# A change to a kernel

A Trainium2 kernel in raw Bass. Each change is traced through the code before it is run; then its result is given, and at the end why.

## The inputs

The reference program's inputs, by name, type and shape:

~~~text
x: float32 [16, 112, 256]
ctx_1024: float32 [16, 375, 256]
L0_xattn_w_q: float32 [256, 256]
L0_xattn_b_q: float32 [256]
L0_xattn_w_kv: float32 [256, 512]
L0_xattn_b_kv: float32 [512]
L0_xattn_w_out: float32 [256, 256]
L0_xattn_b_out: float32 [256]
L0_ffn_gW1: float32 [256, 256]
L0_ffn_gb1: float32 [256]
L0_ffn_gW2: float32 [8, 256]
L0_ffn_gb2: float32 [8]
L0_ffn_eW1: float32 [8, 1024, 256]
L0_ffn_eb1: float32 [8, 1024]
L0_ffn_eW2: float32 [8, 256, 1024]
L0_ffn_eb2: float32 [8, 256]
~~~

## The kernel

This version passes the check below. Parts that the changes do not touch are left out, as marked.

~~~python
from contextlib import ExitStack
import concourse.bass as bass
from concourse import mybir
F32 = mybir.dt.float32
F32R = mybir.dt.float32r
BF16 = mybir.dt.bfloat16
I32 = mybir.dt.int32
ALU = mybir.AluOpType
ACT = mybir.ActivationFunctionType
AX_X = mybir.AxisListType.X
P = 128
B, NQ, C = 16, 112, 256
# ... lines 13 to 17 left out
H, D = 16, 16
HH = H // 2
# ... lines 20 to 23 left out
ROOT_STEPS = 3
ROOTS = 3
ROOT_OPS = 1 + 4 * ROOT_STEPS
T = B * NQ
DFF, E = 1024, 8
EBW = E * (DFF + 256) // P
IT = C // P
OT = DFF // P
GB = 4
NG = B // GB
GW = GB * NQ
VW = 2 * D
PAIRS = NQ // 2
GRP = PAIRS // 4
CHUNKS = 4 * OT
HALVES = 16
# ... lines 40 to 46 left out
class Batch:
    def __init__(self, c, i=None):
        self.c, self.i = c, i
    def __add__(self, n):
        return Batch(self.c + n, self.i)
    @property
    def exists(self):
        return self.i is not None or 0 <= self.c < B
    def exists_from(self, first):
        return self.exists and (self.i is not None or self.c >= first)
    @property
    def slot(self):
        return self.c % 2
    def times(self, per, more=0, of=B):
        if self.i is None:
            return min(per * self.c + more, per * of)
        return self.i * (2 * per) + (per * self.c + more)
    def uses(self, per):
        if self.i is None:
            return per * (self.c // 2 + 1)
        return self.i * per + per * (self.c // 2 + 1)
# ... lines 68 to 77 left out
def need(eng, sem, value):
    if isinstance(value, int) and value <= 0:
        return
    eng.wait_ge(sem, value)
def build(nc, x, ctx_t, wq, wk, wv, wo, bo, gw1, small, gb2, w1, eb, w2, out):
    with ExitStack() as stack:
# ... lines 84 to 95 left out
            def take(self, name, shape, dt):
                t = nc.alloc_sbuf_tensor_at(name, shape, dt, offset=self.at)
                self.at += (size(shape, dt) + 63) // 64 * 64
                assert self.at <= self.end, (name, self.at, self.end)
                return t
# ... lines 101 to 110 left out
        bq_sb, bk_sb, bv_sb, gb1_sb = (small_sb[:, 2 * n:2 * n + 2] for n in range(4))
        gw2_sb = small_sb[:, 8:8 + 2 * E].rearrange("p (k e) -> p k e", k=2)
# ... lines 113 to 117 left out
        stats = keep.take("stats", [NQ, 6], F32)
        mean_var = keep.take("mean_var", [NQ, B, 2], F32)
# ... lines 120 to 124 left out
        rstd = keep.take("rstd", [NQ, B], F32)
        maxima = keep.take("maxima", [NQ, 2, H], F32)
        max_parts = keep.take("max_parts", [NQ, 2, 2, HH], BF16)
        recip = keep.take("recip", [NQ, H], F32)
# ... lines 129 to 131 left out
        at_split = lasting.at
        w_split = lasting.take("w_split", [P, 3, 8, P], BF16)
        w_rest = lasting.take("w_rest", [P, 8, P], F32)
        spread = lasting.take("spread", [P, NQ], BF16)
        spread_wide = lasting.take("spread_wide", [P, GRP, 4, 2, B], BF16)
        eb_ring = lasting.take("eb_ring", [P, DFF + C], BF16)
# ... lines 138 to 144 stand in the diff
        pre = Region(start, at_ffn)
        xq = pre.take("xq", [NQ, 2, GB, C], F32)
        xqt_high = pre.take("xqt_high", [P, 2, IT, GW], F32R)
        xqt_low = pre.take("xqt_low", [P, 2, IT, GW], F32R)
        q_f32 = pre.take("q_f32", [P, 2, GB, 2, NQ], F32)
        q_rest = pre.take("q_rest", [P, GB, 2, NQ], F32)
# ... lines 151 to 160 left out
        o_norm = front.take("o_norm", [NQ, H, D], F32)
        ot_high = front.take("ot_high", [P, 2, NQ], F32R)
        ot_low = front.take("ot_low", [P, 2, NQ], F32R)
        x_norm = front.take("x_norm", [NQ, C], F32)
        x_bias = front.take("x_bias", [NQ, C], F32)
        x_mid = front.take("x_mid", [NQ, 2, C], F32)
# ... lines 167 to 171 left out
        w_f32 = front.take("w_f32", [P, 5, IT, C], F32)
# ... lines 173 to 182 left out
        g_relu = gate.take("g_relu", [P, 2, GW], F32)
        h_sums = gate.take("h_sums", [P, 2, NG, NQ], F32)
# ... lines 185 to 190 left out
        WQ, WK, WV, WO, GW1 = range(5)
        k_dram = nc.dram_tensor("k_dram", [2, 3, D, H * KVP], BF16, kind="Internal").ap()
        q_dram = nc.dram_tensor("q_dram", [B, 3, D, H * NQ], BF16, kind="Internal").ap()
        xmid_dram = nc.dram_tensor("xmid_dram", [T, C], F32, kind="Internal").ap()
        eb_dram = nc.dram_tensor("eb_dram", [3, E, DFF + C], BF16, kind="Internal").ap()
        split_dram = nc.dram_tensor("split_dram", [CHUNKS, 3, P, 8 * P], BF16, kind="Internal").ap()
        banks = psum("banks", [P, 8, 512])
# ... lines 198 to 202 left out
        ps_o = banks[:, 6, :]
        ps_w = banks[:, 7, :]
# ... lines 205 to 215 left out
        root_set, eps_added, bits_halved, root_done = sem("root_set"), sem("eps_added"), sem("bits_halved"), sem("root_done")
# ... lines 217 to 230 left out
        o_copied, o_tr, recip_done, o_normed = sem("o_copied"), sem("o_tr"), sem("recip_done"), sem("o_normed")
        ot_mm, ot_high_done, ot_low_done, out_mm = (
            sem("ot_mm"), sem("ot_high_done"), sem("ot_low_done"), sem("out_mm"))
        xb_done, xmid_done, stat_done, aggr_done = (
            sem("xb_done"), sem("xmid_done"), sem("stat_done"), sem("aggr_done"))
        xn_done, xt_mm, xt_done = sem("xn_done"), sem("xt_mm"), sem("xt_done")
        xmid_stored = [sem("xmid_stored0"), sem("xmid_stored1")]
        eb_loaded, eb_cut, eb_zeroed, eb_ready = sem("eb_loaded"), sem("eb_cut"), sem("eb_zeroed"), sem("eb_ready")
        eb_stored = sem("eb_stored")
        g_mm, g_relu_done, g_part = sem("g_mm"), sem("g_relu_done"), sem("g_part")
        pick_set, g_gate_mm, g_t_done = sem("pick_set"), sem("g_gate_mm"), sem("g_t_done")
        part_done, wide_done = sem("part_done"), sem("wide_done")
        spread_mm, spread_done, pads_set = sem("spread_mm"), sem("spread_done"), sem("pads_set")
        y_loaded = sem("y_loaded")
        nat_loaded, turn_mm, turn_copied = sem("nat_loaded"), sem("turn_mm"), sem("turn_copied")
        ring_zeroed, turn_high = sem("ring_zeroed"), sem("turn_high")
        turn_rest, turn_mid, turn_low, turn_stored = sem("turn_rest"), sem("turn_mid"), sem("turn_low"), sem("turn_stored")
# ... lines 248 to 259 left out
        def queries_stored(eng, g):
            if g == 0:
# ... lines 262 to 268 stand in the diff
        ORDER += [("out", OT - 1, 0), ("out", OT - 1, 1)]
        OUTS_UPTO = [sum(kind == "out" for kind, _, _ in ORDER[:m]) for m in range(CHUNKS + 1)]
        SEVEN = (1, 3, 5, 7, 9, 11, 13)
        def on_dve(half):
            n, q = half // HALVES, half % HALVES
            if n == 0:
                return q in (1, 3, 6, 9, 11, 14)
            return q % 2 == 1 if first_half(n - 1) else q in SEVEN
        def dve_halves(half):
# ... lines 278 to 284 stand in the diff
            return 0 <= m < CHUNKS
        def hidden_before(n):
# ... lines 287 to 298 stand in the diff
                form(n + 1, 2 * k)
                form(n + 1, 2 * k + 1)
            def values(start, end):
                for g in range(start, end):
# ... lines 303 to 308 stand in the diff
                    values(2 * k - 2, 2 * k)
                    both(k)
# ... lines 311 to 342 left out
        def number_turn(m, w):
            if turns_alive(m):
                UNIT["turn", m, w] = len(TAKEN)
                TAKEN.append(("turn", 2 * m + w + 1))
        def number_hidden(i, u):
            number(("hidden", i, u), "dve")
        def number_value(n, g):
            if g in UNIT_FROM:
# ... lines 351 to 357 stand in the diff
            return UNIT["value", n, u]
        def hidden_unit(i, u):
            return UNIT["hidden", i, u]
        def turn_unit(m, w):
            return UNIT["turn", m, w]
        def unit_ready(eng, v):
            eng.wait_ge(unit_mm, sum(who != "turn" for who, count in TAKEN[:v + 1]))
        def unit_taken(eng, v):
            if v < 0:
                return
# ... lines 368 to 374 stand in the diff
            return 2 * (half % 3)
        def formed(bank):
            return banks[:, bank:bank + 2, 0:4 * NQ].rearrange("p t (r b) -> p b t r", r=4)
# ... lines 378 to 381 left out
        def _(sp):
            def load_x(g):
                sp.dma_start(x_all[:, GB * g:GB * g + GB, :],
                             x[GB * g:GB * g + GB].rearrange("b q c -> q b c")).then_inc(x_loaded[g], 16)
            def load_w(n, w):
                sp.dma_start(w_f32[:, n], w).then_inc(w_loaded[n], 16)
            def load_context(b):
# ... lines 389 to 393 left out
                sp.dma_start(c_raw[:, b.slot, :, 0:NKV], dram).then_inc(c_loaded[b.slot], 16)
            def load_queries(b, h):
# ... lines 396 to 403 left out
                cols = slice(h * HH * NQ, (h + 1) * HH * NQ)
                q = q_dram[b.times(1)] if b.i is None else q_dram[bass.ds(b.times(1), 1)].rearrange("a p d t -> (a p) d t")
                for row, part, reps in ((0, 0, 3), (3 * D, 1, 2), (5 * D, 2, 1)):
                    src = q[part:part + 1, :, cols].to_broadcast([reps, D, HH * NQ])
# ... lines 408 to 466 left out
            def step(s):
# ... lines 468 to 472 left out
                if (s + -2).exists:
                    b = s + -2
                    need(sp, xmid_done, b.times(1, 1))
                    dst = xmid_dram.rearrange("(b q) c -> b q c", q=NQ)
                    dst = dst[b.times(1)] if b.i is None else dst[bass.ds(b.times(1), 1)].rearrange("a q c -> (a q) c")
# ... lines 478 to 506 left out
                if s.i is None and s.c == TURN_STEP - 1:
                    load_natural(0)
                if s.i is None and s.c == TURN_STEP:
                    sp.wait_ge(eb_cut, 4)
                    sp.dma_start(eb_dram.rearrange("c e (k f) -> (e k) c f", f=EBW), eb_parts[:]).then_inc(eb_stored, 16)
                if s.i is None and s.c == TURN_STEP + 1:
                    store_split(0)
# ... lines 514 to 525 stand in the diff
                need(sp, turn_mm, 2 * m)
                kind, i, a = ORDER[m]
                for t in range(2):
                    cols = slice(P // 2 * t, P // 2 * t + P // 2)
                    if kind == "in":
                        src = w1.rearrange("(e s) p k n -> p e s k n", s=2)[:, :, i // 4, a,
                                                                           P * (i % 4):P * (i % 4) + P]
                        sp.dma_start(w_nat[:, t], src[:, :, cols]).then_inc(nat_loaded, 16)
                        continue
                    src = w2.rearrange("(e c) p k n -> p e c k n", c=OT // 2)[:, :, i // 2, i % 2, :]
                    for part in range(2):
                        half = src.rearrange("p e (j n) -> p e j n", j=2)[:, :, part, P * a:P * a + P]
                        sp.dma_start(w_nat[:, t].rearrange("p (e j) n -> p e j n", j=2)[:, :, part],
                                     half[:, :, cols]).then_inc(nat_loaded, 16)
            def store_split(m):
                if turns_alive(m):
                    sp.wait_ge(turn_low, m + 1)
                    sp.dma_start(split_dram[m].rearrange("c p f -> p c f"),
                                 w_split[:].rearrange("p c q i -> p c (q i)")).then_inc(turn_stored, 16)
            def load_ring(m, part):
                if turns_alive(m):
                    sp.wait_ge(turn_stored, 16 * (m + 1))
                    need(sp, form_mm, HALVES * (m - 1) + HALVES // 2 * (part + 1))
                    if m == 0:
                        sp.wait_ge(ring_zeroed, 1)
                    for n, piece in enumerate(PRODUCT_PARTS):
# ... lines 552 to 579 stand in the diff
                    for j in range(4):
                        for h in range(2):
                            at = 32 * j + B * h
                            sp.dma_start(outs[h, j][:, :, 0:P], y[at:at + B, :, 0:P]).then_inc(out_stored, 16)
            for u in range(UNITS):
                unit_taken(sp, value_unit(CHUNKS - 1, u))
                g, _ = groups(u)
                for j in range(4):
                    for h in range(2):
                        at = 32 * j + B * h
                        sp.dma_start(outs[h, j][:, g, P:C], y[at:at + B, g, P:C]).then_inc(out_stored, 16)
            sp.wait_ge(out_stored, 16 * 8 * (UNITS + 1))
        @block.gpsimd
        def _(pool):
# ... lines 594 to 658 left out
            def step(s):
# ... lines 660 to 666 left out
                if b.exists:
# ... lines 668 to 673 stand in the diff
                if b.exists_from(EARLY + 1):
                    context_low(b)
                if s.i is None and s.c == TURN_STEP - 1:
                    split_biases()
                if s.i is None and s.c == TURN_STEP:
                    pool.memset(ring[:].rearrange("p s i -> p (s i)").bitcast(F32), 0.0).then_inc(ring_zeroed, 1)
# ... lines 680 to 696 stand in the diff
                pool.tensor_tensor(eb_rest[:], eb_rest[:], eb_parts[:, 0], ALU.subtract).then_inc(eb_cut, 1)
                pool.wait_ge(eb_cut, 2)
# ... lines 699 to 723 stand in the diff
        @block.scalar
        def _(act):
            def weight_high(n):
                act.wait_ge(w_loaded[n], 16)
                act.activation(w_high[:, n], w_f32[:, n], ACT.Copy).then_inc(w_high_done, 1)
            def query_high(g):
                act.wait_ge(q_tr, g + 1)
                need(act, q_mm, 2 * (g - 1))
                act.activation(xqt_high[:, g % 2], ps_qt[g % 2][:, :, 0:GW], ACT.Copy).then_inc(q_xhigh, 1)
# ... lines 733 to 740 left out
            def context_high(b):
                need(act, c_loaded[b.slot], b.uses(16))
                need(act, v_mm, b.times(3, -3))
                act.activation(c_high[:, b.slot], c_raw[:, b.slot], ACT.Copy).then_inc(c_high_done, 1)
# ... lines 745 to 764 left out
            def value_evac(b, c, chunks):
                if b.exists:
# ... lines 767 to 771 left out
                    act.activation(v_ones[0:n, b.slot, c:c + chunks, :, 0:D],
                                   ps_w[0:n, 0:chunks * C].rearrange("p (c h d) -> p c h d", c=chunks, h=H), ACT.Copy)\
                        .then_inc(v_evac, 1)
            def max_copy(b, h):
                if b.exists:
                    need(act, max_tr, b.times(2, h + 1))
# ... lines 778 to 787 stand in the diff
                max_copy(Batch(0), 0)
# ... lines 789 to 810 left out
            def turned(m, w):
                if turns_alive(m):
                    act.wait_ge(turn_mm, 2 * m + w + 1)
                    need(act, turn_low, m)
                    act.activation(w_rest[:, 4 * w:4 * w + 4, :].rearrange("p q i -> p (q i)"),
                                   banks[:, turn_bank(m, w), :], ACT.Copy).then_inc(turn_copied, 1)
            def output_evac(b):
                need(act, pv_mm, b.times(4, 4))
                need(act, o_tr, b.times(1))
                act.activation(o_full[:], ps_o[:, 0:4 * NQ], ACT.Copy).then_inc(o_copied, 1)
            def tokens_evac(b):
                need(act, xt_mm, b.times(1, 1))
                at = b.times(1)
                dst = xt[:, :, :, 0:3:2, at:at + 1] if b.i is None else xt[:, :, :, 0:3:2, bass.ds(at, 1)]
                act.activation(dst.rearrange("p a r h s -> p a h (r s)"),
                               ps_xt.rearrange("p (a h r) -> p a h r", a=2, h=2), ACT.Copy).then_inc(xt_done, 1)
            def output_high(b):
                need(act, ot_mm, b.times(1, 1))
                act.activation(ot_high[:], ps_w[:, 0:2 * NQ].rearrange("p (a t) -> p a t", a=2), ACT.Copy)\
                    .then_inc(ot_high_done, 1)
            def last_steps(s):
# ... lines 832 to 849 stand in the diff
                if s.i is None and s.c >= B:
                    return last_steps(s)
                old, last, nxt, new = s + -2, s + -1, s + 1, s + 3
                exp(s, 0)
                max_copy(s, 1)
                if last.exists:
# ... lines 856 to 917 left out
            def taken_by_act(n, q):
# ... lines 919 to 924 left out
                if n == 0 and q == 0:
                    act.wait_ge(xmid_stored[0], 16 * B // 2)
                    act.wait_ge(xmid_stored[1], 16 * B // 2)
# ... lines 928 to 939 stand in the diff
                    unit_ready(act, v)
# ... lines 941 to 947 stand in the diff
        def _(dve):
            def halve_bits(start, end, aggregated, count):
                value, of = aggregated
                n = slice(start, end)
                dve.wait_ge(of, value)
                dve.tensor_scalar(half_var[:, n], mean_var[:, n, 1], EPS, 0.5, ALU.add, ALU.mult)\
                    .then_inc(eps_added, 1)
                dve.wait_ge(eps_added, count)
                dve.tensor_scalar(half_bits[:, n], half_var[:, n].bitcast(I32), 1, None,
                                  ALU.logical_shift_right).then_inc(bits_halved, 1)
            def query_stats(groups):
                for g in groups:
                    dve.wait_ge(x_loaded[g], 16)
                    for b in range(GB * g, GB * g + GB):
                        dve.bn_stats(q_stats[:, b, :], x_all[:, b, :]).then_inc(q_stat, 1)
                for b in range(GB * groups[0], GB * groups[-1] + GB):
                    dve.wait_ge(q_stat, b + 1)
                    dve.bn_aggr(mean_var[:, b, :], q_stats[:, b, :]).then_inc(q_aggr, 1)
# ... lines 966 to 984 left out
            def weight_low(n):
                dve.wait_ge(w_high_done, n + 1)
                dve.tensor_tensor(w_low[:, n], w_f32[:, n], w_high[:, n], ALU.subtract).then_inc(w_low_done[n], 1)
# ... lines 988 to 995 left out
            def max_first(b, h):
                if b.exists:
                    need(dve, max_red, b.times(8, 4 * h + 4))
                    need(dve, max_tr, b.times(2, h - 1))
                    dve.tensor_copy(max_parts[:, h, 0, :], maxima[:, b.slot, HH * h:HH * h + HH]).then_inc(m1_done, 1)
            def max_second(b, h):
                if b.exists:
                    need(dve, m1_done, b.times(2, h + 1))
# ... lines 1004 to 1038 stand in the diff
                max_second(nxt, 0)
# ... lines 1040 to 1070 stand in the diff
            query_stats([1])
            query_norm(0)
# ... lines 1073 to 1087 left out
            dve.tensor_copy(bv_wide[:], bv_sb.unsqueeze(2).to_broadcast([P, 2, NQ])).then_inc(bv_wide_done, 1)
            weight_low(WO)
            query_parts(2)
            reduce_max(Batch(0), 0)
            dve.wait_ge(bias_mm, 1)
# ... lines 1093 to 1100 stand in the diff
                    return
                dve.wait_ge(form_mm, half + 1)
                if n >= 2:
                    unit_ready(dve, value_unit(n - 2, UNITS - 1))
                if n == 0 and q == 1:
                    dve.wait_ge(xmid_stored[0], 16 * B // 2)
                    dve.wait_ge(xmid_stored[1], 16 * B // 2)
# ... lines 1108 to 1110 left out
            def add_value(n, g):
# ... lines 1112 to 1115 left out
                g, cols = groups(u)
                unit_ready(dve, v)
                kind, i, a = ORDER[n]
                if (kind, i, a, u) == ("out", 0, 0, 0):
                    dve.wait_ge(y_loaded, 16 * 8)
                dst = z[:, g, :] if kind == "in" else y[:, g, P * a:P * a + P]
                ps = banks[:, 6 + v % 2, 0:cols].rearrange("p (g o) -> p g o", o=P)
                dve.tensor_tensor(dst, ps, dst, ALU.add).then_inc(unit_dve, 1)
            def relu_hidden(i, u):
                v = hidden_unit(i, u)
                g, cols = groups(u)
# ... lines 1127 to 1132 left out
            dve.tensor_tensor(gate_rest[:], gate_t[:], gate_parts[:, 0], ALU.subtract).then_inc(part_done, 1)
            dve.wait_ge(part_done, 2)
            dve.tensor_copy(gate_parts[:, 1], gate_rest[:]).then_inc(part_done, 1)
            dve.wait_ge(part_done, 3)
# ... lines 1137 to 1143 stand in the diff
        def _(pe):
            pe.wait_ge(ident_set, 3)
            xqt, w_part = (xqt_high, xqt_low), (w_high, w_low)
            def query_transpose(g):
                pe.wait_ge(q_norm, GB * (g + 1))
# ... lines 1149 to 1154 left out
            def query_project(g, m):
                pe.wait_ge(q_xlow, g + 1)
                need(pe, q_evac, 2 * g + m - 1)
                three(pe, ps_q[:, m, 0:GW], lambda a, k: w_part[a][:, WQ, k, P * m:P * m + P],
                      lambda a, k: xqt[a][:, g % 2, k, :], IT).then_inc(q_mm, 1)
# ... lines 1160 to 1244 left out
            def output_back(b):
                if not b.exists:
                    return
                need(pe, o_normed, b.times(1, 1))
                need(pe, v_evac, b.times(2, 6))
                need(pe, xt_done, b.times(1))
                for k in range(IT):
                    last = pe.transpose(ps_w[:, k * NQ:(k + 1) * NQ],
                                        o_norm[:, HH * k:HH * k + HH, :].rearrange("p h d -> p (h d)"),
                                        ident[0:NQ, 0:NQ])
                last.then_inc(ot_mm, 1)
            def output_project(b):
# ... lines 1257 to 1260 left out
                three(pe, ps_w[0:NQ, 0:C], lambda a, k: ot[a][:, k, :], lambda a, k: w_part[a][:, WO, k, :], IT)\
                    .then_inc(out_mm, 1)
            def token_transpose(b):
                if not b.exists:
                    return
                need(pe, xn_done, b.times(1, 1))
                for k in range(IT):
# ... lines 1268 to 1282 stand in the diff
                max_scores(Batch(0), 3)
                value_project(Batch(1), 0)
# ... lines 1285 to 1322 left out
            def turn(m, w):
                if not turns_alive(m):
                    return
                if m == 0:
                    if w == 0:
                        pe.wait_ge(xmid_done, TURN_STEP)
                    else:
                        pe.wait_ge(turn_copied, 1)
# ... lines 1331 to 1336 stand in the diff
                    pe.wait_ge(nat_loaded, 16 * (2 * (m + 1) + 2 * OUTS_UPTO[m + 1]))
                bank = turn_bank(m, w)
                for k in range(4):
                    q = 4 * w + k
                    last = pe.transpose(banks[:, bank, P * k:P * k + P],
                                        w_nat[:].rearrange("p t e (o q) -> p (t e o) q", q=8)[:, :, q], ident[:])
                last.then_inc(turn_mm, 1)
            def last_steps(s):
                if s.c == B:
# ... lines 1346 to 1363 stand in the diff
                if s.i is None and s.c >= B:
                    return last_steps(s)
                old, last, nxt, new = s + -2, s + -1, s + 1, s + 3
# ... lines 1367 to 1372 left out
                if s.i is None and s.c == TURN_STEP + 1:
                    pe.wait_ge(turn_copied, 2)
# ... lines 1375 to 1378 left out
                scores(s, 1)
                if nxt.exists_from(1):
# ... lines 1381 to 1386 stand in the diff
                scores(s, 3)
                max_scores(nxt, 2)
# ... lines 1389 to 1403 left out
                if s.i is None and s.c == TURN_STEP:
                    turn(0, 0)
                scores(s, 9)
                weigh_values(s, 2)
# ... lines 1408 to 1413 stand in the diff
            query_transpose(0)
# ... lines 1415 to 1431 left out
            for m in range(2):
                key_project(Batch(1), m)
                max_scores(Batch(0), m)
                if m == 0:
                    pe.wait_ge(bv_wide_done, 1)
                    for k in range(IT):
                        last = pe.matmul(ps_o[0:NQ, 0:C], bv_wide[:, k, :], w_f32[:, WO, k, :],
# ... lines 1439 to 1441 left out
            pe.wait_ge(q_evac, 2 * NG)
# ... lines 1443 to 1455 stand in the diff
                last = pe.matmul(banks[:, 6, 0:NQ], pick[:, part].rearrange("e t f n -> e (t f n)"),
# ... lines 1457 to 1464 left out
            def form(n, q):
                if n >= CHUNKS:
                    return
                half = HALVES * n + q
                half_taken(half - 3)
                if n == 0 and q == 2:
                    pe.wait_ge(turn_copied, 2 * TURN_EARLY)
                if q % (HALVES // 2) == 0:
                    pe.wait_ge(ring_loaded[q // (HALVES // 2)], 16 * PRODUCTS * (n + 1))
                for r in range(4):
                    for t in range(2):
                        rows = slice(TILE * t, TILE * t + TILE)
                        last = pe.matmul(banks[:, form_bank(half) + t, NQ * r:NQ * r + NQ], ring[rows, 4 * q + r, :],
                                         spread[rows], start=True, stop=True)
                last.then_inc(form_mm, 1)
            def value(n, g):
# ... lines 1481 to 1501 left out
                if biased:
                    at = P * i if kind == "in" else DFF + P * a
# ... lines 1504 to 1518 left out
            def hidden(i, u):
# ... lines 1520 to 1522 left out
                g, _ = groups(u)
                for m, g in enumerate(range(g.start, g.stop)):
# ... lines 1525 to 1531 stand in the diff
def kernel(x, ctx_1024, L0_xattn_w_q, L0_xattn_b_q, L0_xattn_w_kv, L0_xattn_b_kv, L0_xattn_w_out, L0_xattn_b_out,
# ... lines 1533 to 1566 left out
~~~

## The check

Each version is built for the chip and then run in the instruction-level simulator with its race detector on. The run must end, and the outputs must be finite and agree with the reference within bounds. A version can fail by a data race, a semaphore race, a deadlock, NaN or inf, wrong values, a read of memory that it has not written, or a refusal by the build. The simulator fills memory that was never written with NaN and refuses most reads of bytes that still belong to an earlier tile. The race detector takes semaphore waits and drains, with what follows from them, as order. Queue order serves between TensorE's matmuls and transposes, except in the row-tile case below; on another engine it does not order a compute instruction's write after an earlier compute instruction's read, whatever the distance. It also counts as data races, when nothing orders them, two engines on one PSUM bank and 32-partition quadrant, reads included; two matmuls from different row tiles of one tiling mode into one bank and quadrant; and two Pool instructions in which different Q7 cores both read or both write the same 16 partitions, the cores being counted from each operand's start partition. A wait on an engine's compute instruction covers its earlier compute instructions. Most reads of SBUF or PSUM bytes last written under another tensor's name are refused, padding included.

## Change 1, to the kernel above

~~~diff
--- before.py
+++ after.py
@@ -138,7 +138,7 @@
         xt = lasting.take("xt", [P, IT, PAIRS, 3, B], F32)
         at_ffn = lasting.at
         ffn = Region(at_ffn, at_keep)
-        y = ffn.take("y", [P, GRP, C], F32)
+        y = ffn.take("y", [P, GRP, C + 32], F32)
         z = ffn.take("z", [P, GRP, P], F32)
         ht = ffn.take("ht", [P, PAIRS, 3, B], F32)
         wb = [ffn.take(f"wb{n}", [P, NQ, P], F32) for n in range(2)]
@@ -262,7 +262,9 @@
                 eng.wait_ge(q_first_stored, 16)
             eng.wait_ge(q_stored[g], 16 * (GB - 1 if g == 0 else GB))
         GATE_STEP = B - 1
-        GATE_BANKS = [0, 1, 2, 3, 0, 1, 2, 3]
+        GATES = [(g, m, GB * g, GB) for g in range(NG - 1) for m in range(2)]
+        GATES += [(NG - 1, m, B - GB, GB - 1) for m in range(2)] + [(NG, m, B - 1, 1) for m in range(2)]
+        SUMS = 2 * NG
         ORDER = [("in", 0, 0), ("in", 0, 1)]
         for i in range(OT - 1):
             ORDER += [("in", i + 1, 0), ("out", i, 0), ("out", i, 1), ("in", i + 1, 1)]
@@ -278,7 +280,7 @@
             return sum(on_dve(k) for k in range(half + 1))
         def act_halves(half):
             return half + 1 - dve_halves(half)
-        TURN_AHEAD, TURN_EARLY = 3, 2
+        TURN_AHEAD = TURN_EARLY = 3
         TURN_STEP = B - 3
         PRODUCT_PARTS = (0, 0, 0, 1, 1, 2)
         def turns_alive(m):
@@ -287,12 +289,8 @@
             return n >= 2 and ORDER[n - 1][0] == "in" and ORDER[n - 1][2] == 1
         def unit_of(g):
             return max(u for u in range(UNITS) if UNIT_FROM[u] <= g)
-        def opening(form, turn):
-            for q in range(4):
-                form(0, q)
-            turn(TURN_EARLY, 0)
-            turn(TURN_EARLY, 1)
-            for q in range(4, HALVES):
+        def opening(form):
+            for q in range(HALVES):
                 form(0, q)
         def period(n, form, turn, hidden, value):
             def both(k):
@@ -303,6 +301,12 @@
                     value(n, g)
             turn(n + TURN_AHEAD, 0)
             turn(n + TURN_AHEAD, 1)
+            if n == 0:
+                for k in range(HALVES // 2 - 1):
+                    values(2 * k, 2 * k + 2)
+                    both(k)
+                both(HALVES // 2 - 1)
+                return
             both(0)
             if not hidden_before(n):
                 for k in range(1, HALVES // 2):
@@ -351,7 +355,6 @@
                 number(("value", n, unit_of(g)), "act" if first_half(n) else "dve")
         def first_half(n):
             return ORDER[n][0] == "in" and ORDER[n][2] == 0
-        opening(lambda n, q: None, number_turn)
         for n in range(CHUNKS):
             period(n, lambda n, q: None, number_turn, number_hidden, number_value)
         def value_unit(n, u):
@@ -368,7 +371,7 @@
             who, count = TAKEN[v]
             eng.wait_ge({"act": unit_act, "dve": unit_dve, "turn": turn_copied}[who], count)
         def turn_bank(m, w):
-            return (7, 4 + w)[m] if m < TURN_EARLY else 6 + turn_unit(m, w) % 2
+            return (7, 4 + w, 4 + w)[m] if m < TURN_EARLY else 6 + turn_unit(m, w) % 2
         def groups(u):
             return slice(UNIT_FROM[u], UNIT_FROM[u + 1]), P * (UNIT_FROM[u + 1] - UNIT_FROM[u])
         def form_bank(half):
@@ -514,12 +517,14 @@
                 if s.i is None and s.c == TURN_STEP + 2:
                     load_ring(0, 0)
                     load_ring(0, 1)
-                if s.i is None and s.c == TURN_STEP + 3:
-                    load_natural(2)
                     sp.wait_ge(eb_zeroed, 1)
                     sp.wait_ge(eb_stored, 16)
                     for n, piece in enumerate(PRODUCT_PARTS):
                         sp.dma_start(eb_ring[n:TILE:SLOTS], eb_dram[piece]).then_inc(eb_ready, 16)
+                if s.i is None and s.c == TURN_STEP + 3:
+                    load_natural(2)
+                if s.i is None and s.c == TURN_STEP + 4:
+                    load_middles()
             def load_natural(m):
                 if not turns_alive(m):
                     return
@@ -552,28 +557,26 @@
                         src = split_dram[m, piece].rearrange("(r k) f -> r k f", r=2 * E)
                         sp.dma_start(ring[n:P:SLOTS, 32 * part:32 * part + 32, :].rearrange("p s i -> p (s i)"),
                                      src[:, 4 * part:4 * part + 4, :]).then_inc(ring_loaded[part], 16)
+            def load_middles():
+                for slot in range(2):
+                    sp.wait_ge(xmid_stored[slot], 16 * B // 2)
+                sp.wait_ge(xb_done, B)
+                mids = xmid_dram.rearrange("(s h j g) c -> h j s g c", h=2, j=4, g=GRP)
+                for j in range(4):
+                    for h in range(2):
+                        at = 32 * j + B * h
+                        sp.dma_start(y[at:at + B, :, 0:C], mids[h, j]).then_inc(y_loaded, 16)
             steps(sp, step)
             store_split(1)
+            load_natural(3)
             load_ring(1, 0)
-            load_natural(3)
             load_ring(1, 1)
             store_split(2)
-            for slot in range(2):
-                sp.wait_ge(xmid_stored[slot], 16 * B // 2)
-            sp.wait_ge(xt_mm, B)
-            mids = xmid_dram.rearrange("(s h j g) c -> h j s g c", h=2, j=4, g=GRP)
-            def load_y(j):
-                for h in range(2):
-                    at = 32 * j + B * h
-                    sp.dma_start(y[at:at + B], mids[h, j]).then_inc(y_loaded, 16)
             outs = out.rearrange("(s h j g) c -> h j s g c", h=2, j=4, g=GRP)
             for n in range(CHUNKS):
                 load_natural(n + TURN_AHEAD + 1)
                 load_ring(n + 2, 0)
                 store_split(n + TURN_AHEAD)
-                if n < 2:
-                    load_y(2 * n)
-                    load_y(2 * n + 1)
                 load_ring(n + 2, 1)
                 if n == CHUNKS - 1:
                     unit_taken(sp, value_unit(n - 1, UNITS - 1))
@@ -668,6 +671,8 @@
                     if b.i is None and b.c == 0:
                         pool.wait_ge(bias_done, 1)
                     need(pool, xmid_done, b.times(1, 0))
+                    if s.i is None and s.c == B:
+                        pool.wait_ge(xn_done, B - 1)
                     src = x_all[:, b.times(1), :] if b.i is None else x_all[:, bass.ds(b.times(1), 1), :]
                     pool.tensor_tensor(x_bias[:], src, bias_row[:], ALU.add).then_inc(xb_done, 1)
                 b = s + 3
@@ -680,17 +685,21 @@
                 if s.i is None and s.c == TURN_STEP + 1:
                     pool.wait_ge(eb_stored, 16)
                     split(0)
+                if s.i is None and s.c == TURN_STEP + 3:
+                    split_high(1)
                 b = s + -1
                 if b.exists:
                     need(pool, bits_halved, b.times(1, 1) + ROOTS)
                     inverse_root(0, 1, b.times(ROOT_OPS) + ROOT_OPS * ROOTS)
                 if s.i is None and s.c == TURN_STEP + 3:
-                    split(1)
+                    pool.wait_ge(xn_done, B)
+                    split_low(1)
             def split_biases():
                 for g in range(NG):
                     queries_stored(pool, g)
                 pool.wait_ge(stack_set, 16)
                 pool.memset(eb_ring[:], 0.0).then_inc(eb_zeroed, 1)
+                pool.memset(xt[:, :, :, 1, :], 0.0).then_inc(pads_set, 1)
                 pool.wait_ge(eb_loaded, 16)
                 pool.tensor_copy(eb_parts[:, 0], eb_rest[:]).then_inc(eb_cut, 1)
                 pool.wait_ge(eb_cut, 1)
@@ -699,25 +708,29 @@
                 pool.tensor_copy(eb_parts[:, 1], eb_rest[:]).then_inc(eb_cut, 1)
                 pool.wait_ge(eb_cut, 3)
                 pool.tensor_tensor(eb_parts[:, 2], eb_rest[:], eb_parts[:, 1], ALU.subtract).then_inc(eb_cut, 1)
+            def split_high(m):
+                pool.wait_ge(turn_copied, 2 * m + 2)
+                need(pool, turn_stored, 16 * m)
+                pool.tensor_copy(w_split[:, 0], w_rest[:]).then_inc(turn_high, 1)
+                pool.wait_ge(turn_high, m + 1)
+                pool.tensor_tensor(w_rest[:], w_rest[:], w_split[:, 0], ALU.subtract).then_inc(turn_rest, 1)
+            def split_low(m):
+                pool.wait_ge(turn_rest, m + 1)
+                pool.tensor_copy(w_split[:, 1], w_rest[:]).then_inc(turn_mid, 1)
+                pool.wait_ge(turn_mid, m + 1)
+                pool.tensor_tensor(w_split[:, 2], w_rest[:], w_split[:, 1], ALU.subtract).then_inc(turn_low, 1)
             def split(m):
                 if turns_alive(m):
-                    pool.wait_ge(turn_copied, 2 * m + 2)
-                    need(pool, turn_stored, 16 * m)
-                    pool.tensor_copy(w_split[:, 0], w_rest[:]).then_inc(turn_high, 1)
-                    pool.wait_ge(turn_high, m + 1)
-                    pool.tensor_tensor(w_rest[:], w_rest[:], w_split[:, 0], ALU.subtract).then_inc(turn_rest, 1)
-                    pool.wait_ge(turn_rest, m + 1)
-                    pool.tensor_copy(w_split[:, 1], w_rest[:]).then_inc(turn_mid, 1)
-                    pool.wait_ge(turn_mid, m + 1)
-                    pool.tensor_tensor(w_split[:, 2], w_rest[:], w_split[:, 1], ALU.subtract).then_inc(turn_low, 1)
+                    split_high(m)
+                    split_low(m)
             steps(pool, step)
             pool.wait_ge(xt_done, B)
-            pool.memset(xt[:, :, :, 1, :], 0.0).then_inc(pads_set, 1)
             pool.wait_ge(spread_done, 1)
             for h in range(2):
                 gates = spread[:, PAIRS * h:PAIRS * h + PAIRS].rearrange("e (j g) -> e g j", j=4)
                 pool.tensor_copy(spread_wide[:, :, :, h, :], gates.unsqueeze(3).to_broadcast([P, GRP, 4, B]))\
                     .then_inc(wide_done, 1)
+            pool.wait_ge(xmid_stored[0], 16 * B // 2)
             pool.memset(ht[:, :, 1, :], 0.0).then_inc(pads_set, 1)
             for n in range(-1, CHUNKS):
                 split(n + TURN_AHEAD)
@@ -778,10 +791,11 @@
                     need(act, max_loaded[h], b.times(16))
                     act.activation(max_rows[:, h, :], ps_max_t, ACT.Copy).then_inc(max_copied, 1)
             def gate_hidden(n):
-                m = n % 2
+                _, m, _, count = GATES[n]
+                cols = slice(0, count * NQ)
                 act.wait_ge(g_mm, n + 1)
                 need(act, g_part, n - 1)
-                act.activation(g_relu[:, m, :], banks[:, GATE_BANKS[n], 0:GW], ACT.Relu, bias=gb1_sb[:, m:m + 1])\
+                act.activation(g_relu[:, m, cols], banks[:, n % 4, cols], ACT.Relu, bias=gb1_sb[:, m:m + 1])\
                     .then_inc(g_relu_done, 1)
             def first_step():
                 value_evac(Batch(1), 0, 2)
@@ -832,18 +846,18 @@
                 if s.c == B:
                     last = Batch(B - 1)
                     output_evac(last)
+                    gate_hidden(0)
+                    turned(1, 0)
                     tokens_evac(last + -1)
-                    turned(1, 0)
                     output_high(last)
                     turned(1, 1)
-                    gate_hidden(0)
                     gate_hidden(1)
                 else:
-                    gate_hidden(2)
-                    gate_hidden(3)
+                    for n in range(2, 6):
+                        gate_hidden(n)
                     tokens_evac(Batch(B - 1))
-                    gate_hidden(4)
-                    gate_hidden(5)
+                    for n in range(6, len(GATES)):
+                        gate_hidden(n)
             def step(s):
                 if s.i is None and s.c <= 0:
                     return second_step() if s.exists else first_step()
@@ -928,12 +942,12 @@
                 bank = form_bank(half)
                 act.activation(outputs_of(n, q), formed(bank),
                                ACT.Copy).then_inc(form_act, 1)
-            gate_hidden(6)
-            gate_hidden(7)
             act.wait_ge(g_gate_mm, 1)
             act.wait_ge(late_loaded, 16 * 2)
             act.activation(gate_t[:], banks[0:E, 7, 0:NQ], ACT.Identity, bias=gb2_sb[:, 0:1], scale=1.0 / B)\
                 .then_inc(g_t_done, 1)
+            turned(2, 0)
+            turned(2, 1)
             def first_values(n, g):
                 if first_half(n) and g + 1 in UNIT_FROM:
                     v = value_unit(n, unit_of(g))
@@ -941,7 +955,7 @@
                     g, cols = groups(unit_of(g))
                     act.activation(z[:, g, :].rearrange("p g o -> p (g o)"), banks[:, 6 + v % 2, 0:cols], ACT.Copy)\
                         .then_inc(unit_act, 1)
-            opening(taken_by_act, turned)
+            opening(taken_by_act)
             for n in range(CHUNKS):
                 period(n, taken_by_act, turned, lambda i, u: None, first_values)
         @block.vector
@@ -1004,35 +1018,72 @@
                     dve.tensor_tensor(max_parts[:, h, 1, :], maxima[:, b.slot, HH * h:HH * h + HH],
                                       max_parts[:, h, 0, :], ALU.subtract).then_inc(m2_done, 1)
             def gate_sum(n):
-                g, m = n // 2, n % 2
+                g, m, _, count = GATES[n]
                 dve.wait_ge(g_relu_done, n + 1)
-                dve.tensor_reduce(h_sums[:, m, g, :], g_relu[:, m, :].rearrange("p (t b) -> p t b", b=GB),
+                dve.tensor_reduce(h_sums[:, m, g, :], g_relu[:, m, 0:count * NQ].rearrange("p (t b) -> p t b", b=count),
                                   AX_X, ALU.add).then_inc(g_part, 1)
+            def tokens_norm(old):
+                need(dve, root_done, old.times(ROOT_OPS, ROOT_OPS) + ROOT_OPS * ROOTS)
+                dve.tensor_scalar(x_norm[:], x_mid[:, old.slot, :], mean_var[:, 0, 0:1], rstd[:, 0:1],
+                                  ALU.subtract, ALU.mult).then_inc(xn_done, 1)
+            def output_norm(last):
+                need(dve, o_tr, last.times(1, 1))
+                sums = ps_o[0:NQ, :].rearrange("p (h w) -> p h w", w=VW)
+                dve.reciprocal(recip[:], sums[:, :, D]).then_inc(recip_done, 1)
+                need(dve, recip_done, last.times(1, 1))
+                dve.tensor_tensor(o_norm[:], sums[:, :, 0:D], recip[:].unsqueeze(2).to_broadcast([NQ, H, D]),
+                                  ALU.mult).then_inc(o_normed, 1)
+            def output_low(last):
+                need(dve, ot_high_done, last.times(1, 1))
+                dve.tensor_tensor(ot_low[:], ps_w[:, 0:2 * NQ].rearrange("p (a t) -> p a t", a=2), ot_high[:],
+                                  ALU.subtract).then_inc(ot_low_done, 1)
+            def middle(last):
+                need(dve, out_mm, last.times(1, 1))
+                need(dve, xb_done, last.times(1, 1))
+                need(dve, xmid_stored[last.slot], last.uses(16) + -16)
+                dve.tensor_tensor(x_mid[:, last.slot, :], ps_w[0:NQ, 0:C], x_bias[:], ALU.add).then_inc(xmid_done, 1)
+            def middle_stats(last):
+                need(dve, xmid_done, last.times(1, 1))
+                need(dve, xn_done, last.times(1))
+                dve.bn_stats(stats[:], x_mid[:, last.slot, :]).then_inc(stat_done, 1)
+                need(dve, stat_done, last.times(1, 1))
+            def middle_halves(last):
+                dve.bn_aggr(mean_var[:, 0, :], stats[:]).then_inc(aggr_done, 1)
+                halve_bits(0, 1, (last.times(1, 1), aggr_done), last.times(1, 1) + ROOTS)
+            def last_steps(s):
+                if s.c == B:
+                    last = Batch(B - 1)
+                    tokens_norm(last + -1)
+                    output_norm(last)
+                    output_low(last)
+                    gate_sum(0)
+                    gate_sum(1)
+                    middle(last)
+                    middle_stats(last)
+                    middle_halves(last)
+                else:
+                    gate_sum(2)
+                    gate_sum(3)
+                    tokens_norm(Batch(B - 1))
+                    for n in range(4, SUMS):
+                        gate_sum(n)
             def step(s):
+                if s.i is None and s.c >= B:
+                    return last_steps(s)
                 old, last, nxt, new = s + -2, s + -1, s + 1, s + 2
                 max_first(s, 1)
                 max_second(s, 1)
                 if s.i is None and s.c == 0:
                     query_parts(NG - 1)
                 if old.exists:
-                    need(dve, root_done, old.times(ROOT_OPS, ROOT_OPS) + ROOT_OPS * ROOTS)
-                    dve.tensor_scalar(x_norm[:], x_mid[:, old.slot, :], mean_var[:, 0, 0:1], rstd[:, 0:1],
-                                      ALU.subtract, ALU.mult).then_inc(xn_done, 1)
+                    tokens_norm(old)
                 if nxt.exists_from(1):
                     reduce_max(nxt, 0)
                     reduce_max(nxt, 1)
                 if new.exists_from(2):
                     key_second(new)
                 if last.exists:
-                    need(dve, o_tr, last.times(1, 1))
-                    sums = ps_o[0:NQ, :].rearrange("p (h w) -> p h w", w=VW)
-                    dve.reciprocal(recip[:], sums[:, :, D]).then_inc(recip_done, 1)
-                    need(dve, recip_done, last.times(1, 1))
-                    dve.tensor_tensor(o_norm[:], sums[:, :, 0:D], recip[:].unsqueeze(2).to_broadcast([NQ, H, D]),
-                                      ALU.mult).then_inc(o_normed, 1)
-                if s.i is None and s.c == B + 1:
-                    gate_sum(4)
-                    gate_sum(5)
+                    output_norm(last)
                 reduce_max(nxt, 2)
                 reduce_max(nxt, 3)
                 max_first(nxt, 0)
@@ -1040,31 +1091,16 @@
                 if s.i is None and s.c == FIRST_STEP:
                     key_second(new)
                 if last.exists:
-                    need(dve, ot_high_done, last.times(1, 1))
-                    dve.tensor_tensor(ot_low[:], ps_w[:, 0:2 * NQ].rearrange("p (a t) -> p a t", a=2), ot_high[:],
-                                      ALU.subtract).then_inc(ot_low_done, 1)
+                    output_low(last)
                 reduce_max(nxt, 4)
                 if last.exists:
-                    need(dve, out_mm, last.times(1, 1))
-                    need(dve, xb_done, last.times(1, 1))
-                    need(dve, xmid_stored[last.slot], last.uses(16) + -16)
-                    dve.tensor_tensor(x_mid[:, last.slot, :], ps_w[0:NQ, 0:C], x_bias[:], ALU.add).then_inc(xmid_done, 1)
-                if last.exists:
-                    need(dve, xmid_done, last.times(1, 1))
-                    need(dve, xn_done, last.times(1))
-                    dve.bn_stats(stats[:], x_mid[:, last.slot, :]).then_inc(stat_done, 1)
-                    need(dve, stat_done, last.times(1, 1))
+                    middle(last)
+                    middle_stats(last)
                 reduce_max(nxt, 5)
                 if last.exists:
-                    dve.bn_aggr(mean_var[:, 0, :], stats[:]).then_inc(aggr_done, 1)
-                    halve_bits(0, 1, (last.times(1, 1), aggr_done), last.times(1, 1) + ROOTS)
+                    middle_halves(last)
                 reduce_max(nxt, 6)
                 reduce_max(nxt, 7)
-                if s.i is None and s.c == B:
-                    gate_sum(0)
-                    gate_sum(1)
-                    gate_sum(2)
-                    gate_sum(3)
             dve.wait_ge(ones_set, 1)
             query_stats([0])
             weight_low(WQ)
@@ -1093,8 +1129,6 @@
             dve.tensor_tensor(bias_row[:], ps_o[0:NQ, 0:C], bo_row[:], ALU.add).then_inc(bias_done, 1)
             reduce_max(Batch(0), 1)
             steps(dve, step)
-            gate_sum(6)
-            gate_sum(7)
             def taken_by_dve(n, q):
                 half = HALVES * n + q
                 if n >= CHUNKS or not on_dve(half):
@@ -1137,7 +1171,7 @@
             dve.tensor_tensor(gate_parts[:, 2], gate_rest[:], gate_parts[:, 1], ALU.subtract).then_inc(part_done, 1)
             dve.wait_ge(spread_mm, 1)
             dve.tensor_copy(spread[:], banks[:, 6, 0:NQ]).then_inc(spread_done, 1)
-            opening(taken_by_dve, lambda m, w: None)
+            opening(taken_by_dve)
             for n in range(CHUNKS):
                 period(n, taken_by_dve, lambda m, w: None, relu_hidden, add_value)
         @block.tensor
@@ -1268,15 +1302,14 @@
                     last = pe.transpose(ps_xt[:, k * NQ:(k + 1) * NQ], x_norm[:, P * k:P * k + P], ident[0:NQ, 0:NQ])
                 last.then_inc(xt_mm, 1)
             def gate_hidden(n):
-                g, m = n // 2, n % 2
-                pe.wait_ge(xt_done, GB * (g + 1))
+                _, m, first, count = GATES[n]
+                pe.wait_ge(xt_done, first + count)
                 if n > 3:
                     pe.wait_ge(g_relu_done, n - 3)
                 for k in range(IT):
-                    last = pe.matmul(banks[:, GATE_BANKS[n], 0:GW].rearrange("p (h r b) -> p h r b", h=2, b=GB),
-                                     w_f32[:, GW1, k, P * m:P * m + P],
-                                     xt[:, k, :, 0:3:2, GB * g:GB * g + GB].rearrange("p r h s -> p h r s"),
-                                     start=(k == 0), stop=(k == IT - 1))
+                    dst = banks[:, n % 4, 0:count * NQ].rearrange("p (h r b) -> p h r b", h=2, b=count)
+                    src = xt[:, k, :, 0:3:2, first:first + count].rearrange("p r h s -> p h r s")
+                    last = pe.matmul(dst, w_f32[:, GW1, k, P * m:P * m + P], src, start=(k == 0), stop=(k == IT - 1))
                 last.then_inc(g_mm, 1)
             def first_step():
                 max_scores(Batch(0), 2)
@@ -1331,6 +1364,8 @@
                 elif m == 1:
                     if w == 0:
                         pe.wait_ge(exp_done, 12 * B)
+                elif m < TURN_EARLY:
+                    pe.wait_ge(turn_copied, 2 * m + w - 1)
                 else:
                     unit_taken(pe, turn_unit(m, w) - 2)
                 if w == 0:
@@ -1346,18 +1381,19 @@
                     last = Batch(B - 1)
                     weigh_values(last, 3)
                     output_transpose(last)
+                    turn(1, 0)
                     token_transpose(last + -1)
-                    turn(1, 0)
                     turn(1, 1)
                     output_back(last)
-                    gate_hidden(0)
                     output_project(last)
-                    gate_hidden(1)
+                    gate_hidden(2)
+                    gate_hidden(3)
                 else:
-                    for n in range(2, 5):
+                    gate_hidden(4)
+                    gate_hidden(5)
+                    token_transpose(Batch(B - 1))
+                    for n in range(6, len(GATES)):
                         gate_hidden(n)
-                    token_transpose(Batch(B - 1))
-                    gate_hidden(5)
             def step(s):
                 if s.i is None and s.c <= 0:
                     return second_step() if s.exists else first_step()
@@ -1381,6 +1417,8 @@
                     max_scores(nxt, 1)
                 scores(s, 2)
                 output_transpose(last)
+                if s.i is None and s.c == GATE_STEP:
+                    gate_hidden(0)
                 if nxt.exists_from(2):
                     value_project(nxt, 2)
                 token_transpose(old)
@@ -1408,6 +1446,8 @@
                 scores(s, 10)
                 max_scores(nxt, 7)
                 scores(s, 11)
+                if s.i is None and s.c == GATE_STEP:
+                    gate_hidden(1)
                 key_project(new, 1)
                 if s.i is None and s.c == TURN_STEP:
                     turn(0, 1)
@@ -1443,13 +1483,17 @@
             pe.wait_ge(w_low_done[WO], 1)
             pe.wait_ge(w_loaded[GW1], 16)
             steps(pe, step)
-            gate_hidden(6)
-            gate_hidden(7)
-            for n in range(2 * NG):
+            for n in range(SUMS):
                 pe.wait_ge(g_part, n + 1)
-                last = pe.matmul(banks[0:E, 7, 0:NQ], gw2_sb[:, n % 2, :], h_sums[:, n % 2, n // 2, :],
-                                 start=(n == 0), stop=(n == 2 * NG - 1))
+                pe.matmul(banks[0:E, 7, 0:NQ], gw2_sb[:, n % 2, :], h_sums[:, n % 2, n // 2, :],
+                          start=(n == 0), stop=False)
+            for n in range(SUMS, len(GATES)):
+                pe.wait_ge(g_relu_done, n + 1)
+                last = pe.matmul(banks[0:E, 7, 0:NQ], gw2_sb[:, n % 2, :], g_relu[:, n % 2, 0:NQ],
+                                 start=False, stop=(n == len(GATES) - 1))
             last.then_inc(g_gate_mm, 1)
+            turn(2, 0)
+            turn(2, 1)
             pe.wait_ge(pick_set, 2 + 2 * PRODUCTS)
             pe.wait_ge(part_done, 4)
             for part in range(3):
@@ -1525,7 +1569,7 @@
                     last = pe.transpose(banks[:, 6 + v % 2, P * m:P * m + P], z[:, g, :], ident[:])
                 last.then_inc(unit_mm, 1)
             pe.wait_ge(spread_done, 1)
-            opening(form, turn)
+            opening(form)
             pe.wait_ge(pads_set, 1)
             for n in range(CHUNKS):
                 period(n, form, turn, hidden, value)
~~~

### Trace

**Step 1: the hunks.**
1. `y` rows grow from C to C + 32, so z, ht and wb move up.
2. `GATES` replaces `GATE_BANKS`: ten entries; `SUMS = 8`.
3. `TURN_EARLY` becomes 3.
4. `opening` loses turn 2; period 0 gets its own order; numbering of the opening is dropped.
5. `turn_bank` puts turn 2 in banks 4 and 5.
6. SP: eb_ring loads one step earlier; `load_middles` at step B+1; `load_natural(3)` before `load_ring(1, 0)`.
7. Pool: an `xn_done` wait before the last `x_bias`; `split` cut in two; xt pads zeroed early; `xmid_stored[0]` wait before the ht pads.
8. ACT: gate evacuations sized by count and moved; `turned(2, *)` after `gate_t`.
9. DVE: the step split into helpers, plus `last_steps`.
10. PE: gates 0 and 1 inside step B-1; gates 8 and 9 go straight into the gate product; turn 2 moved.

**Step 2: y.** GRP = 14, so y grows 14·32·4 = 1792 bytes per partition. Both output DMAs name `0:P` and `P:C`, `load_middles` writes `0:C`, and `add_value` stays below C. The gap columns have no visible reader. The region total depends on lines left out.

**Step 3: GATES by hand.** n = 0..5 are groups 0..2 with m = 0, 1 and count 4. n = 6, 7 start at 12 with count 3. n = 8, 9 start at 15 with count 1. Batches sum to 4+4+4+3+1 = 16, matching `scale=1.0 / B`. `h_sums[:, n % 2, n // 2]` at n = 7 is group 3, in shape. For n = 8, `g_relu[:, 0, 0:NQ]` has b = 1, so its order equals the reduced (t b) order. The start flag is at n = 0, the stop at n = 9, so one accumulation group.

**Step 4: is a gate buffer overwritten early?** ACT waits `need(act, g_part, n - 1)`. At n = 8 that is 7: `gate_sum(6)` has read m = 0. At n = 9 it is 8. PE reads g_relu after `g_relu_done` 9 and 10, and nothing rewrites it. In PSUM, n = 4 reuses bank 0 after `g_relu_done` 1, n = 9 reuses bank 1 after 6. Each wait names the previous holder.

**Step 5: gates 0 and 1 in step B-1.** Gate 0 waits `xt_done` 4, gate 1 the same; both are long met. In that step nxt and new do not exist, so max scores and key projections do not run. Bank 0's earlier readers would be DVE reductions of batch B-1's maxima. `max_first(s, 1)` waits for the full `max_red`, and the scores of the second half depend on it, but where PE waits for that transpose is in lines left out. The bank layout of the scores is also left out; turn 1 in banks 4 and 5 waits `exp_done` 12·B, so scores use those. No printed line shows a collision in bank 0.

**Step 6: can the tail deadlock?** Step B on DVE: `tokens_norm(B-2)` needs the root Pool made in step B-1. `output_norm` needs o_tr. `output_low` needs `ot_high_done`, from ACT's `output_high`, from PE's `output_back`, which needs `xt_done` B-1, from `tokens_evac(B-2)`. ACT reaches that after `gate_hidden(0)` (g_mm 1, step B-1) and `turned(1, 0)` (PE's turn before `token_transpose`). PE's `token_transpose` needs xn_done B-1, the first DVE work. `gate_sum(1)` needs ACT's gate 1, after `turned(1, 1)`; g_mm 2 is already there.
Pool at step B: the wait `xn_done, B - 1` is that same first instruction. `split_high(1)` needs turn_copied 4, which needs nothing later from Pool. Then the root of B-1 needs DVE's `middle_halves`. No cycle.

**Step 7: step B+1.** ACT gate 4 needs g_part 3, gate 5 needs 4: DVE does sums 2 and 3 before `tokens_norm(B-1)`. PE issues gates 4 and 5 before `token_transpose(B-1)`. ACT evacuates the tokens next. Gates 6 to 9 follow in the same order everywhere. Gate 8 waits xt_done 16, which ACT's evacuation gives before ACT's own gate 6. It runs through.

**Step 8: bank 7 under the gate product.** Earlier readers are DVE's `middle` and, if `ps_xt` lies there, `tokens_evac(B-1)`. PE has passed xt_done 16 in gate 8, which follows from xn_done 16 and hence xmid_done 16. Both are ordered.

**Step 9: turn 2.** `2 * m + w - 1` gives 3 for w = 0 and 4 for w = 1: `turned(1, 0)` has read bank 4, `turned(1, 1)` bank 5. `load_natural(2)` waits turn_mm 4. ACT's `turned(2, *)` waits turn_low 2, given by `split_low(1)` after xn_done 16, already reached. Form q = 2, half 2, uses banks 4 and 5 and waits turn_copied 6. `load_natural(3)` waits turn_mm 6, which PE meets without SP's later work. `store_split(1)` ahead of it needs turn_low 2 only.

**Step 10: numbering.** Units now begin with turn 3 as units 0 and 1, banks 6 and 7, with no holder to wait for. Bank 6 was read by the spread copy, and PE waits `spread_done`; bank 7 by `gate_t`, and PE waits `part_done` 4. `unit_ready` counts only non-turn entries, so dropping turns leaves it consistent. ACT, DVE and PE call the same `period`. In period 0, values run g = 0..13 over k = 0..6, then `both(7)`; sixteen forms, each once. Value unit 2 takes bank 6 after `turned(3, 0)`, which needs turn_low 3; Pool's `split(2)` needs turn_copied 6 and turn_stored 32, both before period 0's products.

**Step 11: split_high alone.** `w_rest` is rewritten by `turned(2, 0)` only at turn_low 2, after split_low. `w_split[:, 0]` waits turn_stored 16. Pool's own reads wait on turn_high, turn_rest and turn_mid. Order holds.

**Step 12: pads.** The xt memset comes after the stored queries and `eb_ring`'s memset; ACT writes slots `0:3:2`, disjoint elements. PE's `pads_set` 1 still means xt, and 2 still ht, both from Pool in order. The ht memset waits `xmid_stored[0]` but not slot 1; whether ht now reaches slot 1 of x_mid depends on offsets left out.

**Step 13: y loaded early.** The wait on xt_mm B is gone. What remains is both stores complete and xb_done B. A complete store of batch 15 implies xmid_done 16, so all attention reads, `output_project` and `output_low` are past. Still live are `x_norm`, read by the last `token_transpose`, w_f32 and g_relu. If y lay over one of them, that would be a race; the old y coexisted with gates 5 to 7 pending, so only x_norm and the added 1792 bytes are in question. The start of `front` and the sizes before `o_norm` are left out. ht waiting on x_mid's store suggests x_mid, and x_norm shortly below it, lie far above y, past z's 7168 bytes.

**Step 14: DVE last_steps.** `x_norm` is rewritten for B-1 after out_mm 16, which PE issues after reading the previous one. `bn_aggr` follows xn_done 15 in `middle_stats`. The waits moved with their instructions.

**Step 15: weighing.** Every printed count, bank and order agrees. The riskiest access is the early write of y without xt_mm; the closing line is the `xmid_stored` wait, subject to the unseen offsets. The next risk is ht's pad against slot 1 of x_mid. Both would be data races, but neither follows from printed lines. A pass is the likelier forecast.

Verdict before the run: it passes the check (chance of passing: 66 in 100).

### Result

The version passed the check.

## Why change 1 passed

A near version deadlocked:

~~~text
DeadlockException: Deadlock detected!
simulate(): machine quiescent with 44 timeline(s) still parked — deadlock:
  core 0 I-1794: parked on SemWait { wait: SyncWait { sync_type: semaphore, id: 210, ant_name: Some("turn_copied"), wait_mode: sem_ge_imm, wait_value: Some(4), wait_reg: None }, receive_overhead_ns: 8 }
  core 0 I-2819: parked on SemWait { wait: SyncWait { sync_type: semaphore, id: 178, ant_name: Some("ot_mm"), wait_mode: sem_ge_imm, wait_value: Some(16), wait_reg: None }, receive_overhead_ns: 8 }
[cut]
~~~

From that version to this one:

~~~diff
--- before.py
+++ after.py
@@ -672,4 +672,6 @@
                         pool.wait_ge(bias_done, 1)
                     need(pool, xmid_done, b.times(1, 0))
+                    if s.i is None and s.c == B:
+                        pool.wait_ge(xn_done, B - 1)
                     src = x_all[:, b.times(1), :] if b.i is None else x_all[:, bass.ds(b.times(1), 1), :]
                     pool.tensor_tensor(x_bias[:], src, bias_row[:], ALU.add).then_inc(xb_done, 1)
@@ -847,8 +849,8 @@
                     gate_hidden(0)
                     turned(1, 0)
+                    tokens_evac(last + -1)
                     output_high(last)
                     turned(1, 1)
                     gate_hidden(1)
-                    tokens_evac(last + -1)
                 else:
                     for n in range(2, 6):
@@ -1052,6 +1054,6 @@
                 if s.c == B:
                     last = Batch(B - 1)
+                    tokens_norm(last + -1)
                     output_norm(last)
-                    tokens_norm(last + -1)
                     output_low(last)
                     gate_sum(0)
@@ -1381,7 +1383,7 @@
                     output_transpose(last)
                     turn(1, 0)
+                    token_transpose(last + -1)
+                    turn(1, 1)
                     output_back(last)
-                    turn(1, 1)
-                    token_transpose(last + -1)
                     output_project(last)
                     gate_hidden(2)
~~~

It could most easily have broken in step B, where the last attention batch and the tokens of the batch before it share PE and ACT. `output_back(last)` carries `need(pe, xt_done, b.times(1))`, which is 15 for batch 15. The fifteenth `xt_done` comes from ACT's `tokens_evac(last + -1)`, and that waits `xt_mm` 15 from PE's `token_transpose(last + -1)`.

In the near version PE issued `output_back(last)` before `token_transpose(last + -1)`, so PE waited for its own later instruction. ACT closed a second cycle: `output_high(last)` stood before `tokens_evac(last + -1)` and needs `ot_mm` 16, which only that `output_back` gives.

The message fits. I-2819 is parked on `ot_mm` 16, the value `output_high(last)` awaits. I-1794 is parked on `turn_copied` 4, likely Pool's `split_high(1)`: the fourth count comes from `turned(1, 1)`, behind `output_high` on ACT. PE's own wait is likely in the cut part.

Here `token_transpose(last + -1)` precedes `output_back(last)`, and `tokens_evac(last + -1)` precedes `output_high(last)`. Both moves are needed, because either old order alone closes a cycle. The deciding rule comes from the code: an engine's queue cannot pass a wait whose increment depends on work later in that queue. Correcting only one of the two orders was not run.

On a chip. No chip run of this version is shown, and a pass in the simulator leaves that open.

The trace in hindsight. Step 6 decided it: it followed `output_back` to `xt_done` 15, then to `tokens_evac(B-2)` and to `token_transpose` ahead of it. It did not say that the other order would deadlock.

Step 7 has a false phrase: "Gates 6 to 9 follow in the same order everywhere". DVE runs `range(4, SUMS)` with `SUMS` 8, so in the tail it sums gates 6 and 7 and has none for 8 and 9; those enter the gate product from `g_relu`.

Steps 2, 5, 12 and 13 rested partly on left-out lines; 13 guessed at the placement of `x_norm`. Step 13's list of what is still live is also short: the waits of `load_middles` do not cover `x_mid`, whose slot 1 `middle_stats(last)` and `tokens_norm(Batch(B - 1))` may still read after its store. The simulated pass settles for the checker that y fits, that bank 0 is free for gate 0, and that the early y load and the ht pads do not race.

To carry over. When tail work is reordered across engine queues, take each wait inside the moved helpers, such as `xt_done` in `output_back`, and check on every queue of the chain that its producer is issued earlier.
